# A change to a kernel

A Trainium2 kernel in Tile. Each change is traced through the code before it is run; then its result is given, and at the end why.

## The kernel

This version passes the check below. Parts that the changes do not touch are left out, as marked.

~~~python
import math
from contextlib import ExitStack
import concourse.bass as bass
import concourse.tile as tile
from concourse import mybir
from concourse.masks import make_identity
from concourse._compat import with_exitstack
F32 = mybir.dt.float32
I32 = mybir.dt.int32
AF = mybir.ActivationFunctionType
ALU = mybir.AluOpType
AX = mybir.AxisListType
# ... lines 13 to 16 left out
LO, HI = 1e-18, 1e18
P = 128
G = 4
T = G * P
H = 8
class Weights:
# ... lines 23 to 25 left out
    def tile(self, shape, name, dtype=F32):
        return self.const.tile(shape, dtype, tag=name, name=name)
    def w(self, name, t=None):
        w = self.a[name]
        if t is None:
            t = self.tile([P, w.shape[0] // P, w.shape[1]], "w_" + name)
        self.nc.sync.dma_start(t, w.rearrange("(c p) n -> p c n", p=P))
        return t
    def col(self, name):
        v = self.a[name]
        t = self.tile([P, v.shape[0] // P], "c_" + name)
        with self.nc.allow_non_contiguous_dma(reason="a bias vector as columns"):
            self.queue.dma_start(t, v.rearrange("(c p) -> p c", p=P))
        return t
    def row(self, name, first=None, t=None):
        v = self.a[name]
        n = 1
        for s in v.shape:
            n *= s
        n = first or n
        if t is None:
# ... lines 47 to 51 left out
    def row_sum(self, n1, n2, t=None):
        r1, r2 = self.row(n1), self.row(n2, t=t)
        self.nc.gpsimd.tensor_add(r1, r1, r2)
        return r1
    def constants(self):
        nc = self.nc
        self.ident = self.tile([P, P], "ident")
        make_identity(nc, self.ident)
        self.ones = self.tile([P, P // 4], "ones")
# ... lines 61 to 66 stand in the diff
        nch, d = wt.shape[1], wt.shape[2]
        wa = self.tile([P, nch, 2], "wa_" + name)
        for c in range(nch):
            for s in range(2):
                self.nc.vector.scalar_tensor_tensor(
                    scr, wt[:, c, :], 1.0, arow[:, s * d : (s + 1) * d],
                    op0=ALU.mult, op1=ALU.mult, accum_out=wa[:, c, s : s + 1],
                )
        return wa
def over(r, n=G):
    return r[:, None, :].to_broadcast([P, n, r.shape[1]])
def flat(t):
    return t.rearrange("p b d -> p (b d)")
def fast_pass(ctx, tc, a, out):
    nc = tc.nc
    x, xT, adjT = a["x"], a["xT"], a["adjT"]
    TOK, D = x.shape
    NG = TOK // T
    NCH = D // P
    DH = D // H
    HC = P // DH
    FF = a["L0_gnn_W1"].shape[1]
# ... lines 89 to 105 stand in the diff
        return xt
    def load_rest(g):
        ad = w3p.tile([P, G, P], I32, tag="adj", name=f"adj_{g}")
        nc.sync.dma_start(ad, adjT[:, g * G : (g + 1) * G, :])
        xr = io.tile([P, G, D], F32, tag="x", name=f"x_{g}")
        nc.sync.dma_start(
# ... lines 112 to 120 stand in the diff
    for c in range(NCH):
        nc.sync.dma_start(
# ... lines 123 to 129 stand in the diff
    bo = k.row("L0_gnn_bo")
    k.queue = nc.sync
    temp = flat(w1p.tile([P, NF, T], F32, tag="hT", name="temp"))
    taken = [0]
    def cut(*shape):
        n = math.prod(shape)
# ... lines 136 to 153 stand in the diff
    g1c, be1c = k.col("L0_gnn_g1"), k.col("L0_gnn_beta1")
# ... lines 155 to 165 stand in the diff
    h2r, he2r = k.row("L1_gnn_g_ln2"), k.row("L1_gnn_b_ln2")
    def mm_tile(name):
        return ps_s.tile([P, T], F32, tag="s", name=name)
    NU = D + 4
    wu = k.tile([P, NCH, NU], "wu")
    def graph_weights():
        scr = cut(D)
        wa1 = k.columns(gw1, a1, scr, "1")
# ... lines 174 to 179 left out
        yield
        for m in range(NCH):
# ... lines 182 to 186 left out
            nc.scalar.copy(gw1T[:, m, :], pt[:, :D])
        yield
        for m in range(NCH):
# ... lines 190 to 194 left out
                )
            nc.scalar.copy(wu[:, m, : D + 2], pu[:, : D + 2])
            nc.vector.tensor_copy(wu[:, m, D + 2 : D + 3], wa1[:, m, 1:2])
            nc.vector.tensor_copy(wu[:, m, D + 3 :], wa1[:, m, 0:1])
        yield
    c_adj = k.tile([P, NG], "c_adj")
    c_att = k.tile([P, 2, NG, 2], "c_att")
    c_gat = k.tile([P, NG, 2, G], "c_gat")
# ... lines 203 to 209 stand in the diff
                nc.tensor.transpose(
                    pt[:, b * P : (b + 1) * P], y[:, b, c * P : (c + 1) * P], k.ident
                )
            nc.scalar.activation(
                yT[:, c, :], pt, AF.Identity, bias=bc[:, c : c + 1], scale=gc[:, c : c + 1]
            )
# ... lines 216 to 301 stand in the diff
        def begun(r):
            pa = ps_1.tile([P, T], F32, tag="fa", name=f"ph1_{n}_{r}")
            product(pa, B11, a11, r, True)
            return pa
        pa = begun(0)
# ... lines 307 to 357 stand in the diff
                s()
                continue
# ... lines 360 to 371 stand in the diff
        nc.vector.scalar_tensor_tensor(
            flat(scr), flat(ad), 1.0, flat(ad),
            op0=ALU.subtract, op1=ALU.mult, accum_out=c_adj[:, g : g + 1],
        )
    def projections(S):
        n, xt = str(S["g"]), S["xt"]
        for o, w, bias in (("qT", wq, bq), ("kT", wk, bk)):
            S[o] = w1p.tile([P, NCH, T], F32, tag=o, name=f"{o}_{n}")
            for m in range(NCH):
                pq = mm_tile(f"pq_{n}_{m}")
                for c in range(NCH):
                    nc.tensor.matmul(
                        pq, w[:, c, m * P : (m + 1) * P], xt[:, c, :],
                        start=(c == 0), stop=(c == NCH - 1),
                    )
                nc.scalar.activation(S[o][:, m, :], pq, AF.Identity, bias=bias[:, m : m + 1])
                yield
        for b in range(G):
            S["v", b] = v = w1p.tile([P, 2 * D], F32, tag=f"v{b}", name=f"v_{n}_{b}")
            pv = mm_tile(f"pv_{n}_{b}")
            for c in range(NCH):
                nc.tensor.matmul(
                    pv, xt[:, c, b * P : (b + 1) * P], wv[:, c].rearrange("p r d -> p (r d)"),
                    start=(c == 0), stop=(c == NCH - 1),
                )
            nc.vector.tensor_add(v, pv, bv)
            yield
    def scores(S, p):
        qT, kT = S["qT"], S["kT"]
        n = f"{S['g']}_{p}"
        pss = [ps_s.tile([P, 2, NCH, P], F32, tag="s", name=f"ps_{n}_{s}") for s in range(HC)]
        for u in range(2):
            bs = slice((2 * p + u) * P, (2 * p + u + 1) * P)
            for c in range(NCH):
                for s in range(HC):
                    rs = slice(s * DH, (s + 1) * DH)
                    nc.tensor.matmul(
                        pss[s][:, u, c, :], kT[rs, c, bs], qT[rs, c, bs],
                        start=True, stop=True,
                    )
        S["e", p] = e = w1p.tile([P, HC, 2, NCH, P], F32, tag="e", name="e_" + n)
        for s in range(HC):
            nc.scalar.activation(e[:, s], pss[s], AF.Exp, scale=SCALE)
    def masked(S, p):
        S["pm", p] = pm = w1p.tile(
            [P, HC, 2, NCH, P], F32, tag="pm", name=f"pm_{S['g']}_{p}"
        )
        for s in range(HC):
            nc.vector.tensor_mul(
                pm[:, s], S["e", p][:, s],
                S["ad"][:, pair(p), None, :].to_broadcast([P, 2, NCH, P]),
            )
    def sums(S, p):
        e, pm = S["e", p], S["pm", p]
        n = f"{S['g']}_{p}"
        pden = ps_s.tile([P, 2, NCH, P], F32, tag="s", name="pden_" + n)
        pav = ps_1.tile([P, 2, NCH, P], F32, tag="av", name="pav_" + n)
        for s in range(HC):
            nc.tensor.matmul(
                pden[s * DH : (s + 1) * DH], k.ones, e[:, s], start=True, stop=True
            )
        for u in range(2):
            v = S["v", 2 * p + u]
            for c in range(NCH):
                for r, m in enumerate((e, pm)):
                    for s in range(HC):
                        d0 = r * D + c * P + s * DH
                        nc.tensor.matmul(
                            pav[s * DH : (s + 1) * DH, u, c, :],
                            v[:, d0 : d0 + DH], m[:, s, u, c, :],
                            start=(r == 0), stop=(r == 1),
# ... lines 443 to 457 stand in the diff
        for p in range(G // 2):
            scores(S, p)
# ... lines 460 to 467 stand in the diff
                b = 2 * p + s
                for c in range(NCH):
                    nc.tensor.matmul(
# ... lines 471 to 482 stand in the diff
        nc.sync.dma_start(hbm, line)
        nc.sync.dma_start(t, hbm.partition_broadcast(P))
        return t
    def edges(target, source, S, l):
        n = f"{S['g']}_{l}"
        S["att"] = s = w2p.tile([P, G, P], F32, tag="gs", name="gs_" + n)
        for b in range(G):
# ... lines 490 to 498 stand in the diff
                s[:, b, :], s[:, b, :], 1.0, S["ad"][:, b, :],
                op0=ALU.mult, op1=ALU.mult, accum_out=den[:, b : b + 1],
            )
        rd = small.tile([P, G], F32, tag="gr", name="gr_" + n)
        nc.vector.tensor_scalar(rd, den, LO, None, op0=ALU.max)
        nc.vector.reciprocal(rd, rd)
        nc.vector.tensor_mul(s, s, rd[:, :, None].to_broadcast([P, G, P]))
        yield
    def layer1(S):
        n, yT = str(S["g"]), S["xT", 2]
        wh = w1p.tile([P, G, NU], F32, tag="wh", name="wh_" + n)
        for b in range(G):
            pw = ps_s.tile([P, T], F32, tag="s", name=f"pw_{n}_{b}")
            for c in range(NCH):
                nc.tensor.matmul(
                    pw[:, :NU], yT[:, c, b * P : (b + 1) * P], wu[:, c, :],
                    start=(c == 0), stop=(c == NCH - 1),
                )
            nc.scalar.copy(wh[:, b, :], pw[:, :NU])
            if b % 2:
                yield
        target = spread(wh[:, :, D + 3], n + "_0")
        yield
        yield from edges(target, wh[:, :, D + 2 : D + 3], S, 0)
        yh = w1p.tile([P, G, D + 2], F32, tag="yh", name="yh_" + n)
        for b in range(G):
            py = ps_s.tile([P, T], F32, tag="s", name=f"py_{n}_{b}")
# ... lines 526 to 528 left out
            nc.scalar.copy(yh[:, b, :], py[:, : D + 2])
        yield
        target = spread(yh[:, :, D + 1], n + "_1")
        yield
        yield from edges(target, yh[:, :, D : D + 1], S, 1)
        for p in range(G // 2):
            po = ps_s.tile([P, T], F32, tag="s", name=f"pg2_{n}_{p}")
            for s in range(2):
                b = 2 * p + s
                nc.tensor.matmul(
# ... lines 539 to 581 stand in the diff
            more = g + 2 < NG
            f1, f2 = first_ffn(S1), second_ffn(S)
            n1, n2 = norm(S1, 1), norm(S, 2)
            pr = at = n0 = none
            if more:
                S2 = st[g + 2] = entered(g + 2)
                pr, at, n0 = projections(S2), attention(S2), norm(S2, 0)
            ready = (lambda: prepared(S2)) if more else (lambda: None)
            if g == 0:
# ... lines 591 to 633 stand in the diff
    good = k.tile([P, 3], "good")
    nc.vector.tensor_reduce(good[:, 0:1], same, AX.X, ALU.min)
    nc.vector.tensor_reduce(good[:, 1:2], ok, AX.X, ALU.min)
    nc.vector.tensor_mul(good[:, 2:3], good[:, 0:1], good[:, 1:2])
    pf = mm_tile("pflag")
    nc.tensor.matmul(pf[:1, :1], good[:, 2:3], k.ones[:, 0:1], start=True, stop=True)
    bad = k.tile([1, 1], "bad", I32)
# ... lines 641 to 643 left out
def general_pass(ctx, tc, a, out):
    nc = tc.nc
    x, xT, adjT = a["x"], a["xT"], a["adjT"]
    TOK, D = x.shape
    NG = TOK // T
    NCH = D // P
    DH = D // H
    HC = P // DH
    R = a["L0_gnn_Wv"].shape[0]
    FF = a["L0_gnn_W1"].shape[1]
    NF = FF // P
    SCALE = 1.0 / math.sqrt(DH)
    const = ctx.enter_context(tc.tile_pool(name="g_const", bufs=1))
    io = ctx.enter_context(tc.tile_pool(name="g_io", bufs=1))
    wp = ctx.enter_context(tc.tile_pool(name="g_work", bufs=1))
    small = ctx.enter_context(tc.tile_pool(name="g_small", bufs=4))
    ps_s = ctx.enter_context(tc.tile_pool(name="g_ps_s", bufs=2, space=PSUM))
    ps_av = ctx.enter_context(tc.tile_pool(name="g_ps_av", bufs=1, space=PSUM))
    ps_mm = ctx.enter_context(tc.tile_pool(name="g_ps_mm", bufs=3, space=PSUM))
# ... lines 663 to 674 left out
    w1, b1, w2 = k.w("L0_gnn_W1"), k.col("L0_gnn_b1"), k.w("L0_gnn_W2")
# ... lines 676 to 680 left out
    u1, c1, u2 = k.w("L1_gnn_w_ff1"), k.col("L1_gnn_b_ff1"), k.w("L1_gnn_w_ff2")
# ... lines 682 to 685 left out
    def gat_weights(s):
        w = k.w("L1_gnn_W" + s)
        wa = k.columns(w, k.row("L1_gnn_a" + s), scr, s)
        wt, wb = k.tile([P, NCH, D + 1], "wt" + s), k.tile([P, NCH, P], "wb" + s)
        nc.vector.tensor_copy(wt[:, :, :D], w)
        nc.vector.tensor_copy(wt[:, :, D : D + 1], wa[:, :, 1:2])
        for c in range(NCH):
            nc.vector.tensor_copy(wb[:, c, :], wa[:, c, 0:1].to_broadcast([P, P]))
# ... lines 694 to 697 left out
    def normed(t, n):
        st = small.tile([P, G, 6], F32, tag="st", name="gst_" + n)
        mv = small.tile([P, G, 2], F32, tag="mv", name="gmv_" + n)
        for b in range(G):
            nc.vector.bn_stats(st[:, b, :], t[:, b, :])
            nc.vector.bn_aggr(mv[:, b, :], st[:, b, :])
        sd = small.tile([P, G], F32, tag="sd", name="gsd_" + n)
        nc.scalar.activation(sd, mv[:, :, 1], AF.Sqrt, bias=k.eps)
        rs = small.tile([P, G], F32, tag="rs", name="grs_" + n)
        nc.vector.reciprocal(rs, sd)
        y = wp.tile([P, G, D], F32, tag="y", name="gy_" + n)
        for b in range(G):
            nc.vector.tensor_scalar(
                y[:, b, :], t[:, b, :], mv[:, b, 0:1], rs[:, b : b + 1],
                op0=ALU.subtract, op1=ALU.mult,
            )
        return y
    def scaled(y, gr, br, n):
        o = wp.tile([P, G, D], F32, tag="res", name="gres_" + n)
        nc.gpsimd.tensor_mul(o, y, over(gr))
        nc.gpsimd.tensor_add(o, o, over(br))
        return o
    def transposed(y, gc, bc, n):
        yT = wp.tile([P, NCH, T], F32, tag="yT", name="gyT_" + n)
        for c in range(NCH):
            pt = mm_tile(f"gpt_{n}_{c}")
            for b in range(G):
                nc.tensor.transpose(
                    pt[:, b * P : (b + 1) * P], y[:, b, c * P : (c + 1) * P], k.ident
                )
            nc.scalar.activation(
                yT[:, c, :], pt, AF.Identity, bias=bc[:, c : c + 1], scale=gc[:, c : c + 1]
            )
        return yT
    def projected(pairs, res, n):
        t = wp.tile([P, G, D], F32, tag="t", name="gt_" + n)
        for p in range(G // 2):
            po = mm_tile(f"gpo_{n}_{p}")
            for s in range(2):
                ops = pairs(2 * p + s)
                for f, (lhs, rhs) in enumerate(ops):
                    nc.tensor.matmul(
                        po[:, s * D : (s + 1) * D], lhs, rhs,
                        start=(f == 0), stop=(f == len(ops) - 1),
                    )
            nc.vector.tensor_add(
                flat(t[:, 2 * p : 2 * p + 2, :]), po, flat(res[:, 2 * p : 2 * p + 2, :])
            )
        return t
    def ffn(inT, wa, ba, func, wb, res, n):
        hT = wp.tile([P, NF, T], F32, tag="hT", name="ghT_" + n)
        for f in range(NF):
            ph = mm_tile(f"gph_{n}_{f}")
            for c in range(NCH):
                nc.tensor.matmul(
                    ph, wa[:, c, f * P : (f + 1) * P], inT[:, c, :],
                    start=(c == 0), stop=(c == NCH - 1),
                )
            nc.scalar.activation(hT[:, f, :], ph, func, bias=ba[:, f : f + 1])
        return projected(
            lambda b: [(hT[:, f, b * P : (b + 1) * P], wb[:, f, :]) for f in range(NF)], res, n
        )
    def attention(oT, qT, kT, v, ad, b):
        bs = slice(b * P, (b + 1) * P)
        n = str(b)
        pav = ps_av.tile([P, 4, P], F32, tag="av", name="gpav_" + n)
        for u in range(HC // 2):
            pss = ps_s.tile([P, 2, 4, P], F32, tag="s", name=f"gps_{n}_{u}")
            for c in range(NCH):
                for s in range(2):
                    rows = slice((2 * u + s) * DH, (2 * u + s + 1) * DH)
                    nc.tensor.matmul(
                        pss[:, s, c, :], qT[rows, c, bs], kT[rows, c, bs], start=True, stop=True
                    )
            nmax = small.tile([P, 2, 2], F32, tag="nmax", name=f"gnm_{n}_{u}")
            nc.vector.tensor_reduce(nmax, pss[:, :, 0:2, :], AX.X, ALU.max, negate=True)
            for c in range(NCH):
                for s in range(2):
                    rows = slice((2 * u + s) * DH, (2 * u + s + 1) * DH)
                    o = pss[:, s, 2 + c, :]
                    nc.tensor.matmul(o, kT[rows, c, bs], qT[rows, c, bs], start=True, stop=False)
# ... lines 779 to 782 left out
            e = wp.tile([P, 4, P], F32, tag="e", name=f"ge_{n}_{u}")
            nc.scalar.activation(
                e.rearrange("p (k c) i -> p k c i", k=2), pss[:, :, 2:4, :], AF.Exp, scale=SCALE
            )
            pm = wp.tile([P, R, 4, P], F32, tag="pm", name=f"gpm_{n}_{u}")
            for r in range(R):
                nc.vector.scalar_tensor_tensor(
                    pm[:, r], ad[:, b : b + 1, :].to_broadcast([P, 4, P]), float(r), e,
                    op0=ALU.is_equal, op1=ALU.mult,
# ... lines 792 to 808 left out
        rd = wp.tile([P, 2, P], F32, tag="rd", name="grd_" + n)
        nc.vector.reciprocal(rd, pav[:, 2:4, :])
        nc.vector.tensor_mul(oT[:, :, bs], pav[:, 0:2, :], rd)
    def gat(hT, weights, mask, n):
        wt, wb = weights
        wh = wp.tile([P, G, D + 1], F32, tag="wh", name="gwh_" + n)
        for b in range(G):
            pw = mm_tile(f"gpw_{n}_{b}")
            for c in range(NCH):
                nc.tensor.matmul(
                    pw[:, : D + 1], hT[:, c, b * P : (b + 1) * P], wt[:, c, :],
                    start=(c == 0), stop=(c == NCH - 1),
                )
            nc.scalar.copy(wh[:, b, :], pw[:, : D + 1])
        pb = mm_tile("gpb_" + n)
        for c in range(NCH):
            nc.tensor.matmul(pb, wb[:, c, :], hT[:, c, :], start=(c == 0), stop=(c == NCH - 1))
        s = wp.tile([P, G, P], F32, tag="gs", name="ggs_" + n)
        for b in range(G):
            nc.scalar.activation(
                s[:, b, :], pb[:, b * P : (b + 1) * P], AF.Identity, bias=wh[:, b, D : D + 1]
            )
        nc.vector.scalar_tensor_tensor(s, s, ALPHA, s, op0=ALU.mult, op1=ALU.max)
        nc.vector.copy_predicated(flat(s), flat(mask), neg.to_broadcast([P, T]))
        nm = small.tile([P, G], F32, tag="gm", name="ggm_" + n)
        nc.vector.tensor_reduce(nm, s, AX.X, ALU.max, negate=True)
        den = small.tile([P, G], F32, tag="gd", name="ggd_" + n)
        for b in range(G):
            nc.scalar.activation(
                s[:, b, :], s[:, b, :], AF.Exp, bias=nm[:, b : b + 1],
                accum_out=den[:, b : b + 1],
            )
        rd = small.tile([P, G], F32, tag="gr", name="ggr_" + n)
        nc.vector.reciprocal(rd, den)
        att = wp.tile([P, G, P], F32, tag="att", name="gatt_" + n)
        nc.gpsimd.tensor_mul(att, s, rd[:, :, None].to_broadcast([P, G, P]))
        return wh, att
    with tc.For_i(0, NG, 1) as g:
        t0 = g * T
        xt = io.tile([P, NCH, T], F32, tag="xT", name="gxT")
        nc.sync.dma_start(xt, xT[:, bass.ds(t0, T)].rearrange("(c p) t -> p c t", p=P))
        ad = io.tile([P, G, P], I32, tag="adj", name="gadj")
        nc.sync.dma_start(ad, adjT[:, bass.ds(g * G, G), :])
        xr = io.tile([P, G, D], F32, tag="x", name="gx")
        nc.sync.dma_start(xr, x[bass.ds(t0, T), :].rearrange("(b p) d -> p b d", p=P))
        nc.gpsimd.tensor_add(xr, xr, over(bo))
        qT = wp.tile([P, NCH, T], F32, tag="qT", name="gqT")
        kT = wp.tile([P, NCH, T], F32, tag="kT", name="gkT")
        for o, w, bias in ((qT, wq, bq), (kT, wk, bk)):
            for m in range(NCH):
                pq = mm_tile(f"gpq_{m}")
                for c in range(NCH):
                    nc.tensor.matmul(
                        pq, w[:, c, m * P : (m + 1) * P], xt[:, c, :],
# ... lines 863 to 866 left out
        nc.vector.tensor_scalar(mask, ad, 0.0, None, op0=ALU.is_le)
# ... lines 868 to 886 left out
        yT = transposed(y, g1c, be1c, "0")
        t = ffn(yT, w1, b1, AF.Gelu, w2, scaled(y, g1r, be1b2, "0"), "1")
        y = normed(t, "1")
        yT = transposed(y, g2c, be2c, "1")
        res = scaled(y, g2r, be2r, "1")
        wh, att = gat(yT, gats[0], mask, "0")
        hT1 = wp.tile([P, NCH, T], F32, tag="yT", name="gh1T")
# ... lines 894 to 904 left out
        yT = transposed(y, h1c, he1c, "2")
# ... lines 906 to 923 left out
    B, N, D = x.shape
# ... lines 925 to 940 left out
~~~

## The check

Each version is built for the chip and then run in the instruction-level simulator with its race detector on. The run must end, and the outputs must be finite and agree with the reference within bounds. A version can fail by a data race, a semaphore race, a deadlock, NaN or inf, wrong values, a read of memory that it has not written, or a refusal by the build. The simulator fills memory that was never written with NaN and refuses most reads of bytes that still belong to an earlier tile. Tile gives a tile its slot at its first write; tiles of one tag take their slots in the order in which the code first writes them, while other ready work may be reordered; a deadlock over slots is found when the kernel is built. The race detector takes semaphore waits and drains, with what follows from them, as order. Queue order serves between TensorE's matmuls and transposes, except in the row-tile case below; on another engine it does not order a compute instruction's write after an earlier compute instruction's read, whatever the distance. It also counts as data races, when nothing orders them, two engines on one PSUM bank and 32-partition quadrant, reads included; two matmuls from different row tiles of one tiling mode into one bank and quadrant; and two Pool instructions in which different Q7 cores both read or both write the same 16 partitions, the cores being counted from each operand's start partition. A wait on an engine's compute instruction covers its earlier compute instructions. Most reads of SBUF or PSUM bytes last written under another tensor's name are refused, padding included.

## Change 1, to the kernel above

~~~diff
--- before.py
+++ after.py
@@ -61,6 +61,9 @@
         nc.vector.memset(self.ones, 1.0)
         self.eps = self.tile([P, 1], "eps")
         nc.vector.memset(self.eps, EPS)
+        self.lo = self.tile([P, 1], "lo")
+        nc.vector.memset(self.lo, LO)
+        self.none = self.tile([1, 1], "none")
         self.mhalf = self.tile([P, G], "mhalf")
         nc.vector.memset(self.mhalf, -0.5)
     def columns(self, wt, arow, scr, name):
@@ -89,17 +92,20 @@
     NF = FF // P
     SCALE = 1.0 / math.sqrt(DH)
     const = ctx.enter_context(tc.tile_pool(name="const", bufs=1))
-    io = ctx.enter_context(tc.tile_pool(name="io", bufs=2))
+    io = ctx.enter_context(tc.tile_pool(name="io", bufs=4))
     w2p = ctx.enter_context(tc.tile_pool(name="work", bufs=2))
     w3p = ctx.enter_context(tc.tile_pool(name="work3", bufs=3))
     w1p = ctx.enter_context(tc.tile_pool(name="work1", bufs=1))
     small = ctx.enter_context(tc.tile_pool(name="small", bufs=4))
+    small2 = ctx.enter_context(tc.tile_pool(name="small2", bufs=1))
     dram = ctx.enter_context(tc.tile_pool(name="dram", bufs=2, space=bass.MemoryType.DRAM))
     ps_s = ctx.enter_context(tc.tile_pool(name="ps_s", bufs=4, space=PSUM))
     ps_1 = ctx.enter_context(tc.tile_pool(name="ps_1", bufs=1, space=PSUM))
     k = Weights(tc, const, a)
     def load_xT(g):
-        xt = w1p.tile([P, NCH, T], F32, tag="xT", name=f"xT_{g}")
+        xt = (w2p if g == 1 else w1p).tile(
+            [P, NCH, T], F32, tag="yT" if g == 1 else "xT", name=f"xT_{g}"
+        )
         nc.sync.dma_start(
             xt, xT[:, g * T : (g + 1) * T].rearrange("(c p) t -> p c t", p=P)
         )
@@ -112,9 +118,12 @@
             xr, x[g * T : (g + 1) * T, :].rearrange("(b p) d -> p b d", p=P)
         )
         return ad, xr
+    def entered(g):
+        xt = load_xT(g)
+        ad, xr = load_rest(g)
+        return dict(xt=xt, ad=ad, x=xr, g=g)
     k.constants()
-    first = {"g": 0}
-    first["xt"] = load_xT(0)
+    first = dict(g=0, xt=load_xT(0))
     wq, wk = k.w("L0_gnn_Wq"), k.w("L0_gnn_Wk")
     bq, bk = k.col("L0_gnn_bq"), k.col("L0_gnn_bk")
     wv = k.tile([P, NCH, 2, D], "wv")
@@ -123,7 +132,7 @@
             wv[:, c], a["L0_gnn_Wv"][0:2, c * P : (c + 1) * P, :].rearrange("r p n -> p r n")
         )
     bv = k.row("L0_gnn_bv", 2 * D)
-    first["ad"], first["xr"] = load_rest(0)
+    first["ad"], first["x"] = load_rest(0)
     for c in range(NCH):
         nc.vector.tensor_sub(wv[:, c, 1], wv[:, c, 1], wv[:, c, 0])
     nc.vector.tensor_sub(bv[:, D:], bv[:, D:], bv[:, :D])
@@ -136,18 +145,21 @@
         taken[0] += n
         t = temp[:, taken[0] - n : taken[0]]
         return t.rearrange("p (c n) -> p c n", c=shape[0]) if len(shape) > 1 else t
-    FH = FF // 2
     B11, B21, B22, T4, T1, T2, T3 = range(7)
     def forms(name):
-        w = k.tile([P, 7, FH], "w_" + name)
-        for i, c, h in ((B11, 0, 0), (B21, 1, 0), (B22, 1, 1), (T1, 0, 1)):
+        kh, nh = a[name].shape[0] // 2, a[name].shape[1] // 2
+        w = k.tile([P, 7, kh // P, nh], "w_" + name)
+        for i, j, h in ((B11, 0, 0), (B21, 1, 0), (B22, 1, 1), (T1, 0, 1)):
             nc.sync.dma_start(
-                w[:, i], a[name][c * P : (c + 1) * P, h * FH : (h + 1) * FH]
+                w[:, i],
+                a[name][j * kh : (j + 1) * kh, h * nh : (h + 1) * nh].rearrange(
+                    "(c p) n -> p c n", p=P
+                ),
             )
         return w
     def combined(w):
         for o, p, q in ((T3, B22, T1), (T1, T1, B11), (T2, B22, T1), (T4, B21, T2)):
-            nc.vector.tensor_sub(w[:, o], w[:, p], w[:, q])
+            nc.gpsimd.tensor_sub(w[:, o], w[:, p], w[:, q])
     gw1, gw2 = (k.w("L1_gnn_W" + s, cut(NCH, D)) for s in "12")
     a1, a2 = (k.row("L1_gnn_a" + s, t=cut(2 * D)) for s in "12")
     wo = k.w("L0_gnn_Wo")
@@ -155,11 +167,12 @@
     w1, b1 = forms("L0_gnn_W1"), k.col("L0_gnn_b1")
     g1r = k.row("L0_gnn_g1")
     be1b2 = k.row_sum("L0_gnn_beta1", "L0_gnn_b2", cut(D))
-    w2 = k.w("L0_gnn_W2")
+    second = entered(1)
+    w2 = forms("L0_gnn_W2")
     g2c, be2c = k.col("L0_gnn_g2"), k.col("L0_gnn_beta2")
     g2r, be2r = k.row("L0_gnn_g2"), k.row("L0_gnn_beta2")
     u1, c1 = forms("L1_gnn_w_ff1"), k.col("L1_gnn_b_ff1")
-    u2 = k.w("L1_gnn_w_ff2")
+    u2 = forms("L1_gnn_w_ff2")
     h1c, he1c = k.col("L1_gnn_g_ln1"), k.col("L1_gnn_b_ln1")
     h1r = k.row("L1_gnn_g_ln1")
     he1c2 = k.row_sum("L1_gnn_b_ln1", "L1_gnn_b_ff2", cut(D))
@@ -203,7 +216,7 @@
     c_out = k.tile([P, NG, G, 2], "c_out")
     seeded = ps_1.tile([P, T], F32, tag="fb", name="seeded")
     def transposed(y, gc, bc, n):
-        yT = w3p.tile([P, NCH, T], F32, tag="yT", name="yT_" + n)
+        yT = w2p.tile([P, NCH, T], F32, tag="yT", name="yT_" + n)
         for c in range(NCH):
             pt = ps_s.tile([P, T], F32, tag="s", name=f"pt_{n}_{c}")
             for b in range(G):
@@ -216,86 +229,105 @@
         return yT
     def pair(p):
         return slice(2 * p, 2 * p + 2)
-    def added(S, i, p, po, res):
-        n = f"{i}_{S['g']}"
-        if p == 0:
-            S["t", i] = w3p.tile([P, G, D], F32, tag="t", name="t_" + n)
+    def variances(S, i, bs):
+        if ("mv", i) not in S:
             S["mv", i] = (
                 c_out[:, S["g"]] if i == 3
-                else small.tile([P, G, 2], F32, tag="mv", name="mv_" + n)
-            )
-        t, mv = S["t", i], S["mv", i]
-        nc.vector.tensor_add(flat(t[:, pair(p), :]), po, flat(res[:, pair(p), :]))
-        st = small.tile([P, 2, 6], F32, tag="st", name=f"st_{n}_{p}")
-        for s in range(2):
-            nc.vector.bn_stats(st[:, s, :], t[:, 2 * p + s, :])
-            nc.vector.bn_aggr(mv[:, 2 * p + s, :], st[:, s, :])
+                else small.tile([P, G, 2], F32, tag="mv", name=f"mv_{i}_{S['g']}")
+            )
+        st = small.tile([P, 2, 6], F32, tag="st", name=f"st_{i}_{S['g']}_{bs.start}")
+        for b in range(bs.start, bs.stop):
+            nc.vector.bn_stats(st[:, b % 2, :], S["x"][:, b, :])
+        for b in range(bs.start, bs.stop):
+            nc.vector.bn_aggr(S["mv", i][:, b, :], st[:, b % 2, :])
+    def added(S, i, p, po):
+        x = flat(S["x"][:, pair(p), :])
+        nc.vector.tensor_add(x, po, x)
+        variances(S, i, pair(p))
     def root(S, i, bs=slice(0, G)):
         n = f"{i}_{S['g']}_{bs.start}"
         S["rs", i] = rs = small.tile([P, G], F32, tag="rs", name="rs_" + n)
         nc.vector.tensor_scalar(rs[:, bs], S["mv", i][:, bs, 1], EPS, None, op0=ALU.add)
         nc.gpsimd.tensor_tensor(rs[:, bs], rs[:, bs], k.mhalf[:, bs], op=ALU.pow)
     def normed(S, i, bs=slice(0, G)):
-        t, mv, rs = S["t", i], S["mv", i], S["rs", i]
+        x, mv, rs = S["x"], S["mv", i], S["rs", i]
+        if i < 3:
+            sh = small.tile([P, G], F32, tag="sh", name=f"sh_{i}_{S['g']}")
+            nc.vector.scalar_tensor_tensor(
+                sh, mv[:, :, 0], -1.0, rs, op0=ALU.mult, op1=ALU.mult
+            )
         for b in range(bs.start, bs.stop):
-            nc.vector.tensor_scalar(
-                t[:, b, :], t[:, b, :], mv[:, b, 0:1], rs[:, b : b + 1],
-                op0=ALU.subtract, op1=ALU.mult,
-            )
+            if i < 3:
+                nc.scalar.activation(
+                    x[:, b, :], x[:, b, :], AF.Identity, bias=sh[:, b : b + 1],
+                    scale=rs[:, b : b + 1],
+                )
+            else:
+                nc.vector.tensor_scalar(
+                    x[:, b, :], x[:, b, :], mv[:, b, 0:1], rs[:, b : b + 1],
+                    op0=ALU.subtract, op1=ALU.mult,
+                )
     rows = {0: (g1r, be1b2), 1: (g2r, be2r), 2: (h1r, he1c2), 3: (h2r, he2r)}
     cols = {0: (g1c, be1c), 1: (g2c, be2c), 2: (h1c, he1c)}
-    def scaled(S, i, p):
-        t = S["t", i]
-        if p == 0:
-            S["res", i] = t if i == 3 else w3p.tile(
-                [P, G, D], F32, tag="res", name=f"res_{i}_{S['g']}"
-            )
-        o = S["res", i]
-        nc.vector.tensor_mul(o[:, pair(p)], t[:, pair(p)], over(rows[i][0], 2))
-        nc.vector.tensor_add(o[:, pair(p)], o[:, pair(p)], over(rows[i][1], 2))
+    def scaled(S, i, step, ps=range(G // 2)):
+        for p in ps:
+            x = S["x"][:, pair(p)]
+            op = (nc.vector.tensor_mul, nc.vector.tensor_add)[step]
+            op(x, x, over(rows[i][step], 2))
     def norm(S, i):
         root(S, i)
         yield
         normed(S, i)
         yield
-        for p in range(G // 2):
-            scaled(S, i, p)
+        for step in range(2):
+            scaled(S, i, step)
             yield
     TH = T // 2
     def turned(S, i):
         n = f"{i}_{S['g']}"
-        S["xT", i + 1] = yT = transposed(S["t", i], *cols[i], n)
+        S["xT", i + 1] = yT = transposed(S["x"], *cols[i], n)
         if i == 1:
             return
         S["yS", i + 1] = ys = w1p.tile([P, 4, TH], F32, tag="yS", name="yS_" + n)
         a11, a21, a12, a22 = (yT[:, c, h * TH : (h + 1) * TH] for c in range(2) for h in range(2))
         nc.vector.tensor_sub(ys[:, 2], a11, a21)
         nc.vector.tensor_add(ys[:, 0], a21, a22)
-        nc.vector.tensor_sub(ys[:, 1], ys[:, 0], a11)
+        nc.vector.tensor_sub(ys[:, 1], a22, ys[:, 2])
         nc.vector.tensor_sub(ys[:, 3], a12, ys[:, 1])
     def ffn(S, i, wa, ba, func, wb_):
         n = f"{i}_{S['g']}"
-        yT, ys = S["xT", i], S["yS", i]
+        yT, ys, x = S["xT", i], S["yS", i], S["x"]
         a11, _, a12, a22 = (yT[:, c, h * TH : (h + 1) * TH] for c in range(2) for h in range(2))
         s1, s2, s3, s4 = (ys[:, m] for m in range(4))
         hT = w1p.tile([P, NF, T], F32, tag="hT", name="hT_" + n)
+        h2 = w1p.tile([P, NF // 2, TH], F32, tag="h2", name="h2_" + n)
+        h3 = w1p.tile([P, NF // 2, TH], F32, tag="h3", name="h3_" + n)
         RN = NF // 4
         def product(bank, form, m, r, start=False):
             for s in range(2):
                 f = 2 * r + s
                 nc.tensor.matmul(
-                    bank[:, s * TH : (s + 1) * TH], wa[:, form, f * P : (f + 1) * P], m,
+                    bank[:, s * TH : (s + 1) * TH], wa[:, form, 0, f * P : (f + 1) * P], m,
                     start=start and s == 0, stop=True, skip_group_check=True,
                 )
-        def hidden(r, k2, h):
-            f = k2 * NF // 2 + 2 * r
-            return hT[:, f : f + 2, h * TH : (h + 1) * TH]
+        def product2(bank, form, m, start=False):
+            for s in range(2):
+                for f in range(NF // 2):
+                    nc.tensor.matmul(
+                        bank[:, s * P : (s + 1) * P], m[:, f, s * P : (s + 1) * P],
+                        wb_[:, form, f, :], start=start and s + f == 0, stop=True,
+                        skip_group_check=True,
+                    )
+        def hidden(k2, h, r=None):
+            f0, f1 = (0, NF // 2) if r is None else (2 * r, 2 * r + 2)
+            return hT[:, k2 * NF // 2 + f0 : k2 * NF // 2 + f1, h * TH : (h + 1) * TH]
         def activated(src, r, k2, h):
+            o = hidden(k2, h, r)
             for s in range(2):
                 f = k2 * NF // 2 + 2 * r + s
                 nc.scalar.activation(
-                    hidden(r, k2, h)[:, s], src[:, s * TH : (s + 1) * TH] if src is not None
-                    else hidden(r, k2, h)[:, s], func, bias=ba[:, f : f + 1],
+                    o[:, s], o[:, s] if src is None else src[:, s * TH : (s + 1) * TH], func,
+                    bias=ba[:, f : f + 1],
                 )
         def halves(t):
             return t.rearrange("p (s t) -> p s t", s=2)
@@ -307,51 +339,82 @@
         nc.scalar.copy(seeded, pa)
         yield
         for r in range(RN):
+            rs = slice(2 * r, 2 * r + 2)
             pe = ps_1.tile([P, T], F32, tag="fe", name=f"ph7_{n}_{r}")
             product(pe, T3, s3, r, True)
             p7 = w1p.tile([P, T], F32, tag="p7", name=f"p7_{n}_{r}")
             nc.scalar.copy(p7, pe)
             yield
             product(seeded, T2, s2, r)
-            u2 = w1p.tile([P, T], F32, tag="u2", name=f"u2_{n}_{r}")
-            nc.scalar.copy(u2, seeded)
+            p16 = w1p.tile([P, T], F32, tag="p16", name=f"p16_{n}_{r}")
+            nc.scalar.copy(p16, seeded)
             yield
             product(pa, B21, a12, r)
             activated(pa, r, 0, 0)
             yield
+            product(seeded, T1, s1, r)
+            nc.vector.tensor_add(hidden(1, 1, r), halves(seeded), halves(p7))
+            activated(None, r, 1, 1)
+            yield
             product(pe, T4, a22, r)
-            nc.vector.tensor_add(hidden(r, 0, 1), halves(pe), halves(u2))
+            nc.vector.tensor_add(hidden(0, 1, r), halves(pe), halves(p16))
             activated(None, r, 0, 1)
-            yield
-            product(seeded, T1, s1, r)
-            nc.vector.tensor_add(hidden(r, 1, 1), halves(seeded), halves(p7))
-            activated(None, r, 1, 1)
             yield
             if r + 1 < RN:
                 pa = begun(r + 1)
                 yield
             product(seeded, B22, s4, r)
             activated(seeded, r, 1, 0)
+            nc.vector.tensor_sub(h3[:, rs], hidden(0, 0, r), hidden(0, 1, r))
+            nc.vector.tensor_add(hidden(0, 1, r), hidden(0, 1, r), hidden(1, 1, r))
+            nc.vector.tensor_sub(h2[:, rs], hidden(1, 1, r), h3[:, rs])
             if r + 1 < RN:
                 nc.scalar.copy(seeded, pa)
             yield
-        for p in range(G // 2):
-            po = ps_1.tile([P, T], F32, tag="fe" if p else "fa", name=f"po_{n}_{p}")
-            for s in range(2):
-                b = 2 * p + s
-                for f in range(NF):
-                    nc.tensor.matmul(
-                        po[:, s * D : (s + 1) * D], hT[:, f, b * P : (b + 1) * P], wb_[:, f, :],
-                        start=(f == 0), stop=(f == NF - 1),
-                    )
-                    if f == NF // 2 - 1 or (f == NF - 1 and s == 0):
-                        yield
-            added(S, i, p, po, S["res", i - 1])
-            yield
+        def quarter(q, k2):
+            return x[:, pair(q), k2 * P : (k2 + 1) * P]
+        def bank(t):
+            return t[:, : 2 * P].rearrange("p (b d) -> p b d", b=2)
+        def part(name):
+            return small2.tile([P, 2, P], F32, tag=name, name=f"{name}_{n}")
+        pa = ps_1.tile([P, T], F32, tag="fa", name=f"po1_{n}")
+        product2(pa, B11, hidden(0, 0), True)
+        nc.scalar.copy(seeded[:, : 2 * P], pa[:, : 2 * P])
+        yield
+        pe = ps_1.tile([P, T], F32, tag="fe", name=f"po7_{n}")
+        product2(pe, T3, h3, True)
+        x22 = part("x22")
+        nc.vector.tensor_add(x22, bank(pe), quarter(1, 1))
+        yield
+        product2(seeded, T2, h2)
+        x21 = part("x21")
+        nc.vector.tensor_add(x21, bank(seeded), quarter(1, 0))
+        yield
+        product2(pa, B21, hidden(1, 0))
+        nc.vector.tensor_add(quarter(0, 0), bank(pa), quarter(0, 0))
+        yield
+        product2(seeded, T1, hidden(0, 1))
+        nc.vector.tensor_add(quarter(1, 1), bank(seeded), x22)
+        for r in range(RN):
+            rs = slice(2 * r, 2 * r + 2)
+            nc.vector.tensor_sub(hidden(1, 0, r), hidden(1, 0, r), h2[:, rs])
+        yield
+        product2(pe, T4, hidden(1, 1))
+        nc.vector.tensor_add(quarter(1, 0), bank(pe), x21)
+        variances(S, i, pair(1))
+        yield
+        product2(seeded, B22, hidden(1, 0))
+        nc.vector.tensor_add(quarter(0, 1), bank(seeded), quarter(0, 1))
+        yield
+        variances(S, i, pair(0))
+        yield
     def first_ffn(S):
         yield from ffn(S, 1, w1, b1, AF.Gelu, w2)
     def second_ffn(S):
         yield from ffn(S, 3, u1, c1, AF.Relu, u2)
+    def table(func):
+        nc.scalar.activation(k.none, k.eps[:1], func)
+    gelu, exp = lambda: table(AF.Gelu), lambda: table(AF.Exp)
     def in_order(*steps):
         for s in steps:
             if callable(s):
@@ -360,12 +423,8 @@
             gen, n = s if isinstance(s, tuple) else (s, 1)
             for _ in range(n):
                 next(gen, None)
-    def entered(g):
-        xt = load_xT(g)
-        ad, xr = load_rest(g)
-        return dict(xt=xt, ad=ad, xr=xr, g=g)
     def prepared(S):
-        g, xr, ad = S["g"], S["xr"], S["ad"]
+        g, xr, ad = S["g"], S["x"], S["ad"]
         for p in range(G // 2):
             nc.vector.tensor_add(xr[:, pair(p)], xr[:, pair(p)], over(bo, 2))
         scr = w2p.tile([P, G, P], F32, tag="gs", name=f"scr_{g}")
@@ -443,15 +502,20 @@
                         )
         g, oT = S["g"], S["oT"]
         rd = w1p.tile([P, 2, NCH, P], F32, tag="rd", name="rd_" + n)
-        den = rd.rearrange("p u c i -> p (u c i)")
         nc.scalar.activation(
             rd, pden, AF.Identity, accum_out=c_att[:, 1, g, p : p + 1]
         )
-        nc.vector.tensor_reduce(c_att[:, 0, g, p : p + 1], den, AX.X, ALU.min)
-        nc.vector.reciprocal(den, den)
+        nc.scalar.activation(
+            pden, pden, AF.Relu, bias=k.lo, scale=-1.0, accum_out=c_att[:, 0, g, p : p + 1]
+        )
+        yield
+        nc.vector.reciprocal(rd[:, 0], rd[:, 0])
+        yield
+        nc.vector.reciprocal(rd[:, 1], rd[:, 1])
         for u in range(2):
             bs = slice((2 * p + u) * P, (2 * p + u + 1) * P)
             nc.vector.tensor_mul(oT[:, :, bs], pav[:, u], rd[:, u])
+        yield
     def attention(S):
         n = str(S["g"])
         S["oT"] = oT = w1p.tile([P, NCH, T], F32, tag="oT", name="oT_" + n)
@@ -460,8 +524,7 @@
             yield
             masked(S, p)
             yield
-            sums(S, p)
-            yield
+            yield from sums(S, p)
         for p in range(G // 2):
             po = mm_tile(f"pwo_{n}_{p}")
             for s in range(2):
@@ -471,12 +534,12 @@
                         po[:, s * D : (s + 1) * D], oT[:, c, b * P : (b + 1) * P], wo[:, c, :],
                         start=(c == 0), stop=(c == NCH - 1),
                     )
-            added(S, 0, p, po, S["xr"])
+            added(S, 0, p, po)
             yield
     def spread(columns, n):
         pr = ps_s.tile([P, T], F32, tag="s", name="pr_" + n)
         nc.tensor.transpose(pr[:G, :P], columns, k.ident)
-        line = small.tile([G, P], F32, tag="line", name="line_" + n)
+        line = small2.tile([G, P], F32, tag="line", name="line_" + n)
         nc.vector.tensor_copy(line, pr[:G, :P])
         t = w2p.tile([P, G, P], F32, tag="spread", name="spread_" + n)
         hbm = dram.tile([G, P], F32, tag="hbm", name="hbm_" + n)
@@ -490,9 +553,10 @@
             nc.scalar.activation(
                 s[:, b, :], target[:, b, :], AF.Identity, bias=source[:, b, :]
             )
+        yield
         nc.vector.scalar_tensor_tensor(s, s, ALPHA, s, op0=ALU.mult, op1=ALU.max)
-        yield
         nc.scalar.activation(s, s, AF.Exp)
+        yield
         den = c_gat[:, S["g"], l, :]
         for b in range(G):
             nc.vector.scalar_tensor_tensor(
@@ -539,43 +603,47 @@
                     po[:, s * D : (s + 1) * D], S["att"][:, b, :], yh[:, b, :D],
                     start=True, stop=True,
                 )
-            added(S, 2, p, po, S["res", 1])
+            added(S, 2, p, po)
         yield
     def store(S, bs=slice(0, G)):
         t0 = S["g"] * T
         nc.sync.dma_start(
             out[t0 + bs.start * P : t0 + bs.stop * P, :].rearrange("(b p) d -> p b d", p=P),
-            S["t", 3][:, bs],
+            S["x"][:, bs],
         )
     ok = k.tile([P, 5], "ok")
     ext = k.tile([P, 5], "ext")
     def checks():
-        nc.vector.tensor_reduce(ext[:, 4:5], c_adj, AX.X, ALU.max)
         gat = c_gat.rearrange("p g l b -> p (g l b)")
-        nc.vector.tensor_reduce(ext[:, 0:1], c_att[:, 0].rearrange("p g u -> p (g u)"), AX.X, ALU.min)
-        nc.vector.tensor_reduce(ext[:, 1:2], gat, AX.X, ALU.min)
-        nc.vector.tensor_reduce(ext[:, 2:3], c_att[:, 1].rearrange("p g u -> p (g u)"), AX.X, ALU.max)
-        nc.vector.tensor_reduce(ext[:, 3:4], gat, AX.X, ALU.max)
-        nc.vector.tensor_scalar(ok[:, 0:2], ext[:, 0:2], LO, None, op0=ALU.is_ge)
-        nc.vector.tensor_scalar(ok[:, 2:4], ext[:, 2:4], HI, None, op0=ALU.is_le)
-        nc.vector.tensor_scalar(ok[:, 4:5], ext[:, 4:5], 0.0, None, op0=ALU.is_le)
+        for i, (t, op) in enumerate(
+            (
+                (gat, ALU.min), (gat, ALU.max), (c_att[:, 1].rearrange("p g u -> p (g u)"), ALU.max),
+                (c_att[:, 0].rearrange("p g u -> p (g u)"), ALU.max), (c_adj, ALU.max),
+            )
+        ):
+            nc.vector.tensor_reduce(ext[:, i : i + 1], t, AX.X, op)
+        nc.vector.tensor_scalar(ok[:, 0:1], ext[:, 0:1], LO, None, op0=ALU.is_ge)
+        nc.vector.tensor_scalar(ok[:, 1:3], ext[:, 1:3], HI, None, op0=ALU.is_le)
+        nc.vector.tensor_scalar(ok[:, 3:5], ext[:, 3:5], 0.0, None, op0=ALU.is_le)
     ET = mybir.EngineType
-    with tc.manual_schedule(engines={ET.PE, ET.Activation, ET.DVE, ET.SP}):
+    with tc.manual_schedule(engines={ET.PE, ET.Activation, ET.DVE, ET.SP, ET.Pool}):
         nc.tensor.matmul(seeded, k.ident, first["xt"][:, 0, :], start=True, stop=True)
         none = iter(())
-        st = [first, entered(1)] + [None] * (NG - 2)
+        st = [first, second] + [None] * (NG - 2)
+        S1 = st[1]
         gw, pr, at = graph_weights(), projections(first), attention(first)
+        pr1, at1 = projections(S1), attention(S1)
+        n0, n1_, n0_ = norm(first, 0), norm(first, 1), norm(S1, 0)
         prepared(first)
-        in_order((pr, 4), gw, (pr, 4), (at, 2), gw, at, gw, (at, 2), lambda: combined(w1), at, (at, 2))
-        n0 = norm(first, 0)
-        in_order((n0, 2), lambda: turned(first, 0), (n0, 2), lambda: combined(u1))
-        S1 = st[1]
-        f1, pr, at = first_ffn(first), projections(S1), attention(S1)
-        n0, n1_ = norm(S1, 0), norm(first, 1)
+        in_order(
+            lambda: combined(w1), (pr, 4), gw, (pr, 4), (at, 2), gw, at, lambda: combined(w2), at, gw, (at, 2), (pr1, 2), at,
+            at, (pr1, 2), (at, 2), at, pr1, at, pr1, (n0, 2), lambda: turned(first, 0), (n0, 2),
+        )
+        f1 = first_ffn(first)
         prepared(S1)
         in_order(
-            (f1, 2), pr, (f1, 2), pr, (f1, 3), pr, (f1, 2), pr, (f1, 4), (at, 2), f1, pr, f1, pr, at, pr,
-            f1, (at, 2), pr, (f1, 2), at, f1, at, f1, at, n0, f1, n0, f1, lambda: turned(S1, 0), n1_, (n0, 2),
+            lambda: combined(u1), (f1, 4), at1, (f1, 4), at1, pr1, (f1, 3), (at1, 3), pr1, f1, at1, f1, at1,
+            f1, f1, (at1, 3), f1, f1, at1, lambda: combined(u2), f1, at1, f1, n0_, f1, n0_, (f1, 2), lambda: turned(S1, 0), n1_, (n0_, 2),
         )
         for g in range(NG - 1):
             S, S1 = st[g], st[g + 1]
@@ -591,43 +659,45 @@
                 in_order((f1, 2), n1_, pr, (f1, 2), lambda: turned(S, 1), (n1_, 2))
                 l1 = layer1(S)
                 in_order(
-                    f1, l1, f1, l1, f1, l1, (f1, 2), pr, (f1, 4), pr, f1, (l1, 2), f1, pr, f1, l1, f1,
-                    l1, pr, f1, pr, f1, (l1, 2), f1, pr, f1, l1, n2, (at, 2), f1, n2, n1, pr,
-                    lambda: turned(S, 2), at,
+                    f1, l1, f1, l1, f1, l1, (f1, 2), pr, (f1, 4), pr, f1, (l1, 3), f1, pr, f1, l1, f1,
+                    l1, pr, f1, pr, f1, (l1, 3), f1, pr, f1, l1, n2, (at, 2), f1, n2, f1, n1, pr,
+                    lambda: turned(S, 2), (at, 3),
                 )
             else:
                 n3 = norm(st[g - 1], 3)
                 in_order(
-                    n3, (f1, 2), pr, (f1, 2), l1, (n0_, 2), (f1, 2), l1, f1, n3, (f1, 2), pr, n3,
-                    (f1, 4), pr, n3, lambda: store(st[g - 1]), l1, f1, l1, f1, pr, (f1, 2),
-                    l1, f1, n2, f1, n2, at, f1, at, pr, lambda: turned(S, 2), pr, f1, at, f1, pr, n1,
+                    pr, lambda: turned(S1, 0), pr, f1, f2_, n3, f1, n0_, (f1, 4), n0_, (f1, 2), n3, l1, f1, f1, l1, n3,
+                    (f1, 3), pr, n3, lambda: store(st[g - 1]), f1, f1, exp, l1, l1, pr, f1, l1, f1,
+                    f1, l1, n2, f1, at, n2, at, f1, pr, lambda: turned(S, 2), pr, (at, 3), f1, f1, pr, n1,
                 )
             if not more:
                 break
             l1 = layer1(S1)
             in_order(
-                f2, pr, n1, f2, (n2, 2), f2, at, (f2, 2), lambda: turned(S1, 1), (f2, 2), at, (n1, 2),
-                (f2, 2), l1, ready, (f2, 4), l1, at, f2, l1, f2, at, f2, at, n0, f2, n0, f2, l1, f2,
-                lambda: turned(S2, 0), (f2, 3), l1,
-            )
-            n0_ = n0
+                f2, pr, f2, n1, (n2, 2), f2, at, (f2, 2), lambda: turned(S1, 1), (f2, 2), at, (n1, 2),
+                (f2, 2), l1, at, ready, (f2, 4), l1, f2, at, f2, l1, (f2, 2), at, at, f2, at, n0, l1, f2,
+                n0, l1, gelu, f2, l1, f2,
+            )
+            n0_, f2_ = n0, f2
         in_order((f2, 2), n1, (f2, 2), lambda: turned(S1, 1), (n2, 2))
         l1 = layer1(S1)
         in_order(
-            f2, (l1, 2), f2, l1, (n1, 2), (f2, 8), (l1, 2), f2, l1, f2, l1, (f2, 4), (l1, 2), f2, l1,
+            f2, (l1, 2), f2, l1, (n1, 2), (f2, 8), (l1, 3), f2, l1, f2, l1, (f2, 4), (l1, 3), f2, l1,
         )
         n2, n3 = norm(S1, 2), norm(S, 3)
-        in_order(n2, f2, n2, f2, lambda: turned(S1, 2))
+        in_order(n2, f2, n2, (f2, 2), lambda: turned(S1, 2))
         f2 = second_ffn(S1)
-        in_order((f2, 14), (n2, 2), (n3, 4), lambda: store(S), (f2, 4))
+        in_order((f2, 14), (n2, 2), (n3, 4), lambda: store(S), (f2, 2))
         checks()
-        for p in range(G // 2):
+        in_order((f2, 4))
+        for p in (1, 0):
             root(S1, 3, pair(p))
             normed(S1, 3, pair(p))
-            scaled(S1, 3, p)
+            for step in range(2):
+                scaled(S1, 3, step, (p,))
             store(S1, pair(p))
-            if p == 0:
-                in_order((f2, 4))
+            if p == 1:
+                in_order((f2, 2))
     same = flat(w2p.tile([P, G, P], F32, tag="gs", name="same"))[:, : NG * G * 2]
     fin = c_out.rearrange("p g b s -> p (g b s)")
     nc.vector.tensor_tensor(same, fin, fin, op=ALU.is_equal)
~~~

### Trace

1. Hunks in order.
- Constants: `lo` [P,1] memset to LO, and `none` [1,1] with no write there.
- Pools: `io` goes to 4, `small2` (bufs=1) is new, and `xT_1` moves into the `yT` tag of `w2p`.
- `second = entered(1)` comes early. `forms` becomes [P,7,kh/P,nh] and also serves w2 and u2; `combined` moves to Pool.
- `yT` drops to two slots. Tags `t` and `res` go, and everything is in place in `S["x"]`.
- `normed` runs on ScalarE for i<3. `scaled` and `norm` step by mul, then add.
- `ffn` uses seven products for the second matmul too, with `h2`, `h3`, `x21`, `x22`.
- `sums` becomes a generator with a Relu check written into `pden`. `edges` gains a yield and `line` moves to `small2`. `checks` and the schedule are reordered, and Pool is scheduled manually.

2. Sizes. The tail of the schedule takes 14+2+4+2 = 22 steps of f2. `ffn` yields 1 + (7·RN − 1) + 8, so RN=2, NF=8, FF=1024; with D=256, DH=32 and HC=4. Then u1 is [P,7,1,512] and w2 is [P,7,4,128]. `wa[:, form, 0, f*P:...]` runs f=0..3, and `wb_[:, form, f, :]` also runs f=0..3. Indices fit.

3. Space. Growth: w2 and u2 +12288, h2/h3 +8192, io +8192, x21/x22 +2048, sh about +128, lo and none about +64. Shrinkage: yT −4096, t and res −24576, line −1536. Net is about +704 bytes. Visible total: const about 85200, work1 84064, w2p 16384, w3p 6144, io 16384, small2 2560, small about 768, so about 211500 against about 208 KiB. It is tight, and some constant tiles are in lines left out, so the sum is not exact. No overflow is shown.

4. First product algebra. `combined`: T3=B22−B12, T1=B12−B11, T2=B22−T1, T4=B21−T2. `turned`: S3=a11−a21, S1=a21+a22, S2=a22−S3=a21+a22−a11, S4=a12−S2. In `ffn`, seeded=P1, then +P6 (saved in p16), then +P5; `hidden(1,1)`=seeded+p7=P1+P6+P5+P7=C22. Next pe=P7+P4, and with p16 that gives C21. Then seeded+P3 gives C12, and pa+P2 gives C11. The swapped order of T1 and T4 is harmless because p16 was copied before P5 was added.

5. Second product. Is A overwritten too early? Within each r: h3=A11−A21, then `hidden(0,1)`=A21+A22=S1, then h2=A22−h3=S2. All four blocks are activated by then; A12 is activated just above. P1, P7, P6 and P2 read A11, h3, h2 and the original `hidden(1,0)`. Only after the B21 step does `hidden(1,0)` become A12−S2=S4, used by B22. P5 reads S1 and P4 reads A22. Outputs: x22=P7+res, C22=seeded+x22; x21=U2+res, C21=(P7+P4)+x21; C12=seeded+res. Each residual quarter is read before it is overwritten. The result is right.

6. PSUM bits. `product2` sets start only at s+f==0. Per the Trainium skill, first_mm clears the whole bank's bits on its quadrants, so s=1,f=0 finds clear bits and overwrites, and later ones add. For `seeded` there is no start: the 512-column identity matmul set its bits, ScalarE copies leave them alone, and matmuls then add onto the copied P1. The second half uses columns 0..255 only, copied and read alike. Good.

7. Does starting f1 before f2 has ended corrupt `seeded`? In the loop's second list f2 counts 2, 3, 5, 7, 9, 13, 14, 15, 17, 18, 19, 20, 21. Step 21 is B22 with its read of seeded; step 22 is `variances(S, i, pair(0))` alone. The next trip runs f1 once (copying into seeded), then `f2_`, then n3. Every seeded read is emitted before the new write, and n3's root follows the variances.

8. f1 in the else branch counts 1, 2, 6, 8, 10, 13, 15, 16, 17, 18, 19, 20, then `turned(S, 2)`, then 22, then n1. The yS slot rewritten there was last read at step 14. For g=0, f1 totals 22 before n1, with one spare call absorbed by `next(gen, None)`. The opening list has f1 at 22 before `n1_`.

9. yT with two slots: xT_1, (0,g0), (0,g1), (1,g0), (2,g0), (1,g1), (0,g2). Does the third find xT_1 free? pr1 gets 6 steps in the first list and 2 in the second: all eight projections precede `turned(S1, 0)`. (1,g0) needs f1(first) beyond step 14, which holds. (2,g0) needs (0,g1) or (1,g0) free: f1(S1) is at 22, and layer1's `wh` matmuls on (1,g0) are long issued. (1,g1) needs (1,g0) free; layer1's `wh` matmuls are long issued. (0,g2) needs (2,g0), last read by f2 at step 14 while f2 stands at 21. No cycle.

10. Attention now has 12 steps. First list, `at`: 2, 3, 4, 6, then pr1's q (after scores 1), 7, 8, kT, 10, 11, v0, 12, v1. v0 and v1 were last read in step 3. In the else branch, pr 5 and 6 (v0, v1) precede `(at, 3)`, and pr 7 and 8 precede at 8. at1 ends at 12 before `n0_`. Layer1 has 12 steps: g=0 gives 1+1+1+3+1+1+3+1; later groups take 6 then 6; the tail takes 12. n2 always follows.

11. In-place x. `turned` must see normalized but unscaled data. First: `(n0, 2)`, turned, `(n0, 2)`. Later: n0 twice, turned at the next trip, then two `n0_` by f1 step 6, ahead of the residual reads at 16 on. n1 and n2 show the same pattern. The four x slots: x_{g+2} reuses x_{g−2}, whose store is emitted in trip g−1. adj_{g+2} reuses adj_{g−1}, whose layer1 ended in trip g−1.

12. Operands. sh=−mean·rs with scale rs gives (x−mean)·rs. `normed` for i=3 skips sh, so pair-wise rs reads stay within written columns. Relu(LO−den) writes fp32 PSUM from ScalarE, which is legal; the sum is 0 when healthy and the check is `is_le` 0. `checks` column ranges 0, 1:3 and 3:5 match the tuple. `none` is written by `table` and never read. Pool subtractions touch SBUF only and start at partition 0 on every operand, so each Q7 core stays on its own 16 partitions.

13. Tail. After `(f2, 2)` and `(f2, 4)` f2 stands at 20, which includes variances(pair 1); root, scale and store for p=1 follow, then two steps give pair 0. The B22 step touches only quarter(0,1), so the stored pair 1 is not altered.

14. Weighing. No count, slot or formula disagrees. The riskiest new access is f1's copy into `seeded` with f2 unfinished, closed by `nc.vector.tensor_add(quarter(0, 1), bank(seeded), quarter(0, 1))` being step 21. The residual risk is the tight SBUF total. The forecast is that the version passes.

Verdict before the run: it passes the check (chance of passing: 83 in 100).

### Result

The version passed the check. It also gave the right result on a Trainium2 chip.

## Why change 1 passed

A near version produced NaN or inf:

~~~text
NonfiniteError: dt.float32@none_95_set:[[1, 1], [1, 1]]_acted has 1 nonfinite elements, 100%
~~~

From that version to this one:

~~~diff
--- before.py
+++ after.py
@@ -65,5 +65,4 @@
         nc.vector.memset(self.lo, LO)
         self.none = self.tile([1, 1], "none")
-        nc.vector.memset(self.none, 0.0)
         self.mhalf = self.tile([P, G], "mhalf")
         nc.vector.memset(self.mhalf, -0.5)
@@ -415,5 +414,5 @@
         yield from ffn(S, 3, u1, c1, AF.Relu, u2)
     def table(func):
-        nc.scalar.activation(k.none, k.none, func)
+        nc.scalar.activation(k.none, k.eps[:1], func)
     gelu, exp = lambda: table(AF.Gelu), lambda: table(AF.Exp)
     def in_order(*steps):
~~~

The place where it could most easily have broken is the table warm-up `nc.scalar.activation(k.none, k.eps[:1], func)`. The calls `gelu` and `exp` are issued again and again in the loop over g. Each one reads `k.eps`, which `constants` fills with `nc.vector.memset(self.eps, EPS)` and which `table` does not write. So each result is a function of the same small constant and stays finite, however many groups run. `k.none` is then only an output, which is why its memset could go.

The near version cleared `k.none` once and used it as both input and output. Each call then fed on the last result: gelu(0) = 0, exp gives 1, gelu about 0.84, exp about 2.3, then about 10, then about 2e4. The next exp overflows fp32. That is the fifth `exp`; NG is not printed, so the exact call is likely rather than read off. The message fits: one nonfinite element, 100% of a [1, 1] tile named for `none`, marked `_acted`, hence the activation's output and not a read of unwritten bytes. The rule is in the code plus the message: the checker rejects a nonfinite result of an activation even in a scratch cell that feeds no output.

The trace in hindsight. No step decided this risk: step 12 said "`none` is written by `table` and never read", which is true, but it did not follow the input `k.eps[:1]` or the repeated calls. The trace reached the pass mainly by its schedule counts, the product algebra and the PSUM bits, which recount correctly.

Step 9 is false in "last read by f2 at step 14": the last read of that yT tile is `product(pe, T4, a22, r)` in step 13 of the generator; step 14 reads `s4`, from `ys`. The order it closed still holds.

Step 3's total rested on constant tiles in left-out lines; the result settles that the space sufficed.

To carry over. When a dummy activation that only warms a table is called repeatedly, check that its input is a written constant and not its own output, since a chain of `Exp` calls reaches inf even in a cell nobody uses.
